# A change to a kernel

A Trainium2 kernel in raw Bass. Each change is traced through the code before it is run; then its result is given, and at the end why.

## The inputs

From the reference program:

~~~python
kernel_name = 'mk_conv_attn_hybrid_d2_conv_nhwc768_r2_c5be90'
~~~

The reference program's inputs, by name, type and shape:

~~~text
x: float32 [4, 32, 32, 384]
L0_conv_in_proj_w: float32 [384, 384]
L0_conv_conv_w: float32 [192, 1, 3, 3]
L0_conv_conv_b: float32 [192]
L0_conv_x_proj_w: float32 [4, 56, 192]
L0_conv_dt_projs_w: float32 [4, 192, 24]
L0_conv_dt_projs_b: float32 [4, 192]
L0_conv_A_logs: float32 [768, 16]
L0_conv_Ds: float32 [768]
L0_conv_out_norm_g: float32 [192]
L0_conv_out_norm_b: float32 [192]
L0_conv_out_proj_w: float32 [384, 192]
L1_attn_w_qkv: float32 [384, 1152]
L1_attn_b_qkv: float32 [1152]
L1_attn_w_proj: float32 [384, 384]
L1_attn_b_proj: float32 [384]
L1_ffn_router_w: float32 [384, 8]
L1_ffn_w1: float32 [8, 384, 1536]
L1_ffn_b1: float32 [8, 1536]
L1_ffn_w2: float32 [8, 1536, 384]
L1_ffn_b2: float32 [8, 384]
~~~

## The kernel

This version passes the check below. Parts that the changes do not touch are left out, as marked.

~~~python
from contextlib import ExitStack
import concourse.bass as bass
from concourse import mybir
ALU = mybir.AluOpType
ACT = mybir.ActivationFunctionType
AX = mybir.AxisListType
F32 = mybir.dt.float32
BF16 = mybir.dt.bfloat16
U32 = mybir.dt.uint32
B, HW, C, DI, N, R, K = 4, 32, 384, 192, 16, 24, 4
S = HW * HW
T = B * S
P = 128
CT = C // P
H2 = P // 2
J = DI // H2
NP = B // 2
NQ = NP * 2 * J
OJ = 2 * J
PART = 3
DR = 2 * R
SR = 2 * N
BR = PART * SR
UN = 2 * N
HALF = S // 2
HALVES = 2 * OJ
FETCH_AT = 11
RING = 8
DRING = 2
HRING = 8
LAG = 5
GROUP = 3
LEAD = 4
XRING = 5
PADW = HW + 2
TAPS, PE_TAPS = 9, 4
FILLS = 3 * J
IN_P = 2 * J
MADE = 4
NT = T // P
TB = S // P
NH = 12
HD = C // NH
E, M = 8, 1536
MT = M // P
CAP = T // E
CPT = CAP // P
GRP = 32
A_LOG_MAX = 84.0
DROPPED = 100000.0
CW = C + 2
CL = C + E
CA = CL + E
TURN_AT = 1
class Count:
    def __init__(self, eng, sem):
        self.eng, self.sem, self.base, self.n, self.loop, self.per = eng, sem, 0, 0, None, 0
    def enter(self, i, per):
        self.base, self.n, self.loop, self.per = self.base + self.n, 0, i, per
    def leave(self, trips):
        assert self.n == self.per, (self.n, self.per)
        self.base, self.n, self.loop = self.base + self.per * trips, 0, None
    def step(self, ins):
        ins.then_inc(self.sem, 1)
        self.n += 1
        v = self.base + self.n
        return v if self.loop is None else self.loop * self.per + v
    def link(self, ins):
        self.eng.wait_ge(self.sem, self.step(ins))
def pool_units(u):
    return u // GROUP
POOL_UNITS = list(range(GROUP - 1, UN, GROUP))
VEC_UNITS = UN - len(POOL_UNITS)
assert VEC_UNITS % DRING == 0
FILL_ORDER = [("in", im, j) for im in range(2) for j in range(J)] + [("conv", 0, j) for j in range(J)]
FILL_ORDER += [("in", 2, 0), ("x", 0, 0), ("in", 2, 1), ("x", 0, 1), ("in", 2, 2), ("x", 0, 2), ("in", 3, 0),
               ("x", 0, 3), ("in", 3, 1), ("in", 3, 2)]
FILL_ORDER += [("conv", 1, j) for j in range(J)] + [("x", 1, k) for k in range(K)]
def emptied(what, a, j):
    return (a // 2 * FILLS + a % 2 * J if what == "in" else a * FILLS + IN_P) + j
def half_of(p, i):
# ... lines 82 to 92 stand in the diff
        self.arena, self.at, self.end = arena, start, end
    def take(self, *dims, dtype=F32, rows=P):
        n = 1
        for d in dims:
            n *= d
        cols = n // 2 if dtype == BF16 else n
        assert self.at + cols <= self.end, (self.at, cols, self.end)
        v = self.arena[0:rows, self.at:self.at + cols]
        self.at += cols
        if dtype != F32:
            v = v.bitcast(dtype)
        if len(dims) > 1:
            names = [f"d{i}" for i in range(len(dims))]
            v = v.rearrange(f"p ({' '.join(names)}) -> p {' '.join(names)}", **dict(zip(names[1:], dims[1:])))
        return v
def hybrid_block_kernel(nc, a, out):
    with ExitStack() as ctx:
        def sem(name):
            return ctx.enter_context(nc.semaphore(name))
        bc_dram = nc.dram_tensor("bc_parts", (2 * NP, BR, 2, 2, S), BF16, kind="Internal").ap()
        dl_dram = nc.dram_tensor("delta", (2 * NQ, P, S), F32, kind="Internal").ap()
        du_dram = nc.dram_tensor("delta_x", (2 * NQ, P, S), F32, kind="Internal").ap()
        b_dram = nc.dram_tensor("b_rows", (2 * NP, 2, SR, S), F32, kind="Internal").ap()
        z_dram = nc.dram_tensor("z_scratch", (NP, P, J, S), F32, kind="Internal").ap()
        slot_in = nc.dram_tensor("slot_in", (E * CAP, CW), F32, kind="Internal").ap()
        tok_dram = nc.dram_tensor("tokens", (T, C), F32, kind="Internal").ap()
        COLS = 53200
        arena = ctx.enter_context(nc.sbuf_tensor("arena", [P, COLS], F32))
        ALWAYS = 3700
        XY = ALWAYS + NQ * S
        BCD = XY + 8 * S
        PRO = XY + 12 * S
        always = Region(arena, 0, ALWAYS)
        ident, ones = always.take(P), always.take(P)
        eps_col = always.take(1)
        a_neg = always.take(OJ, 2, N)
        dt_bias = always.take(OJ, 2, 1)
        d_sum = always.take(OJ, 1)
        d_two = always.take(2, OJ)
        conv_b, norm_g, norm_b = always.take(J), always.take(J), always.take(J)
        b1_col, bq_col = always.take(E, MT), always.take(CT)
        sel_lhs = always.take(N, P, dtype=BF16)
        dt_w = always.take(OJ, 2, P)
        xy = Region(arena, ALWAYS, XY).take(NQ, S)
        rb = Region(arena, XY, BCD)
        bc = rb.take(2, 2, 2, S, dtype=BF16)
        dlt, dux = rb.take(2, S), rb.take(2, S)
        ra = Region(arena, XY, PRO)
        xt = ra.take(2, CT, S)
        w_in, conv_w = ra.take(CT, 2, J, P), ra.take(J, TAPS)
        gn_sel, gn_back = ra.take(CT, GRP), ra.take(CT, P)
        bst, mv, chan = ra.take(B, CT, 2, 6), ra.take(B, CT, 2), ra.take(B, CT, 2)
        gst, gaff, caff = ra.take(B, 4), ra.take(B, 2), ra.take(B, CT, 2)
        xproj_w = ra.take(K, J, P)
        rest = ra.take(S)
        rw = Region(arena, PRO, COLS)
        z_sb, xpad, conv_diag = rw.take(J, S), rw.take(J, PADW, PADW), rw.take(J, PE_TAPS, P)
        tap_sum = rw.take(2, S)
        parts = rw.take(2, PART, S, dtype=BF16)
        rows = rw.take(2, S)
        MAKE = rw.at
        d_mk, u_mk = rw.take(MADE, S), rw.take(MADE, S)
        xt_far = Region(arena, MAKE, MAKE + 2 * CT * S).take(2, CT, S)
        blank = Region(arena, MAKE + 2 * CT * S, MAKE + 2 * MADE * S).take(CPT, CW)
        BLANK_FROM = 2 * CT - MADE
        w_mk = [xy[:, NQ - 2:NQ], tap_sum]
# ... lines 159 to 164 stand in the diff
        r4 = Region(arena, R4, COLS)
        z4, yt, yg, rst4 = r4.take(2, J, HALF), r4.take(2, J, HALF), r4.take(2, J, HALF), r4.take(HALF)
        KEPT = COLS - P - J * C - P
        w_out, mean_w = Region(arena, KEPT, COLS).take(J, C), Region(arena, KEPT + J * C, COLS).take(P)
        x2 = Region(arena, XY - NT * CW, XY).take(NT, CW)
        r5 = Region(arena, R4 + CT * M, COLS)
        xn5, xnT = r5.take(2, C + 1), r5.take(2, CT, S)
        w_kv, w_qT, w_p = r5.take(CT, 2 * C), r5.take(CT, C), r5.take(CT, CL)
        bkv, head_mask, rt_w = r5.take(2, C), r5.take(C), r5.take(CT, E)
        gram, w_row = r5.take(CT, CL), r5.take(C)
        bd, w_eff = r5.take(CT, P), r5.take(CT, CA)
        m_sb, xk = gram, w_eff[:, :, 0:C]
        wp_T, bq_all = xnT[:, 1].rearrange("p t s -> p (t s)")[:, 0:CT * 4 * P].rearrange("p (c r) -> p c r", c=CT), r5.take(CT, P)
        brow, bproj, col_sum = r5.take(CL), r5.take(CL), r5.take(E)
        bst5, mv5, rstd5 = r5.take(TB, 6), r5.take(TB, 2), r5.take(TB, 1)
        logit, hot, cpos, rank8 = (r5.take(NT, E) for _ in range(4))
        lg, tdif, tstd = r5.take(TB, 2 * E), r5.take(TB), r5.take(NT)
        tot, run, first_off, base = r5.take(E, TB), r5.take(E, TB), r5.take(E, TB), r5.take(E)
        tri = r5.take(P)
        pos, keep = r5.take(NT), r5.take(NT)
        assert r5.at <= KEPT and MAKE + 2 * MADE * S <= KEPT and r4.at <= R4 + CT * M + 2 * (C + 1) + 2 * CT * S
        rg = always
        mx, esum, best = (rg.take(NT) for _ in range(3))
        gate, slot_s, token = rg.take(NT), rg.take(NT, dtype=U32), rg.take(NT, dtype=U32)
        tstat, trstd, tbst, tmv = rg.take(NT, 2), rg.take(NT, 1), rg.take(4, 6), rg.take(4, 2)
        assert rg.at <= XY - NT * CW
        w1 = [Region(arena, R4, R4 + CT * M).take(CT, M), None]
        r6y = Region(arena, ALWAYS, XY)
        w1[1] = r6y.take(CT, M)
        w2 = [None, r6y.take(MT, C)]
        b2_bc = r6y.take(E, C)
        r6 = Region(arena, R4 + CT * M, COLS)
        w2[0] = r6.take(MT, C)
        xe, xeT, h_sb = r6.take(CPT, CW), r6.take(2, CT, CAP), r6.take(MT, CAP)
        y_pre, yo, res = r6.take(2, C), r6.take(CPT, C), r6.take(CPT, C)
        to_row, from_row = r6.take(2, CPT, dtype=U32), r6.take(2, CPT, dtype=U32)
        g_slot = r6.take(2, CPT)
        ps = ctx.enter_context(nc.psum_tensor("ps", [P, 8, 512], F32))
        def pair_of_banks(b):
            return ps[:, b:b + 2, :].rearrange("p b c -> p (b c)")
        FILL_PS = [pair_of_banks(0), pair_of_banks(2)]
        DT_PS = [pair_of_banks(4), pair_of_banks(6)]
        def fill_slot(what, a, j):
            return FILL_PS[FILL_ORDER.index((what, a, j)) % 2]
        B_PS = [pair_of_banks(0), pair_of_banks(2)]
        C_PS, Y_PS = pair_of_banks(4), pair_of_banks(6)
        OP_PAIR, OP_BACK, OP_SEEN = (2, 4, 6, 4), (8, 4, 8, 4), 8
        def op_bank(i, r):
            return OP_PAIR[i] + r
        GRAM_PS = (2, 3)
        SYM_PS, ROW_PS, XK_PS, VK_PS, M_PS, BROW_PS, CUM_PS, WE_PS = 4, 5, (6, 7, 4), 5, (6, 7, 4), 5, 6, (7, 4, 5)
        def attend_bank(i):
            return 4 + (i + 2) % 4
        ld_c, ld_gn, ld_in = sem("ld_consts"), sem("ld_group_sums"), sem("ld_w_in")
        ld_x, ld_far = [sem("ld_x0"), sem("ld_x1")], [sem("ld_far0"), sem("ld_far1")]
        zs_ok, z_st = sem("z_gated"), sem("z_stored")
        token_ok = sem("token_numbers")
        pool_set, dve_c = sem("pool_set"), sem("dve_chain")
        a_cut, a_exp, setup = sem("a_clamped"), sem("a_exp"), sem("dve_setup")
        chan_ok, grp_ok, gaff_ok, caff_ok, xn_ok = (sem(n) for n in ("channel_stats", "group_sums", "group_affine", "channel_affine", "xn_ready"))
# ... lines 225 to 228 left out
        ab_ok, dm_st = sem("abs_ready"), [sem(f"delta_stored{i}") for i in range(MADE)]
        dl_ld, du_ld = [sem("delta_in0"), sem("delta_in1")], [sem("delta_x_in0"), sem("delta_x_in1")]
        rows_ok, rows_st, in_ok = sem("rows_copied"), [sem("rows_stored0"), sem("rows_stored1")], sem("input_on_pool")
        b_ld = [sem(f"b_row{i}") for i in range(XRING)]
# ... lines 233 to 235 left out
        b_ok, c_ok, c_free, dec_ok = (sem(n) for n in ("b_spread", "c_spread", "c_copied", "decay_ready"))
        p1_ok, sc_ok, p2_ok, ya_ok, yev_ok = (sem(n) for n in ("input_ready", "scanned", "readout_ready", "y_added", "y_evacuated"))
# ... lines 238 to 270 left out
        def _(sp):
# ... lines 272 to 278 left out
            for dst, name in CONSTS:
                sp.dma_start(dst, a[name]).then_inc(ld_c, 16)
# ... lines 281 to 293 left out
            def store_parts(p, k):
                o, dr, x = k % 2, k // 2, p * K + k
                sp.wait_ge(split_ok, 2 * x + 2)
                for part in range(PART):
                    for m in range(2):
                        sp.dma_start(bc_dram[p * 2 + o, part * SR:part * SR + SR, dr, m],
                                     parts[H2 + m * SR:H2 + m * SR + SR, k % 2, part]).then_inc(bc_st[k % 2], 16)
                sp.wait_ge(rows_ok, x + 1)
                sp.dma_start(b_dram[p * 2 + o, dr], rows[H2:H2 + SR, k % 2]).then_inc(rows_st[k % 2], 16)
            def store_delta(p, i):
                k, j, q, dr = half_of(p, i)
                m = p * HALVES + i
                sp.wait_ge(d_ok, m + 1)
                sp.dma_start(dl_dram[q * 2 + dr], d_mk[:, m % MADE]).then_inc(dm_st[m % MADE], 16)
                sp.wait_ge(du_ok, m + 1)
                sp.dma_start(du_dram[q * 2 + dr], u_mk[:, m % MADE]).then_inc(dm_st[m % MADE], 16)
            def load_bc(po):
                sp.dma_start(bc[0:BR, po % 2], bc_dram[po]).then_inc(bc_ld, 16)
            def load_delta(q, dr):
                sp.dma_start(dlt[:, dr], dl_dram[q * 2 + dr]).then_inc(dl_ld[dr], 16)
                sp.dma_start(dux[:, dr], du_dram[q * 2 + dr]).then_inc(du_ld[dr], 16)
            for p in range(NP):
                store_z(p)
                store_parts(p, 0)
                for i in range(HALVES):
# ... lines 319 to 321 left out
                if p == 0:
# ... lines 323 to 325 left out
                    for i in range(MADE):
                        sp.wait_ge(dm_st[i], HALVES // MADE * 32)
# ... lines 328 to 331 left out
            def b_row(q, u):
                dr, n = divmod(u, N)
                x = q * len(POOL_UNITS) + pool_units(u)
                if x >= XRING:
                    old_q, old = divmod(x - XRING, len(POOL_UNITS))
                    sp.wait_ge(sc_ok, old_q * UN + POOL_UNITS[old] + 3)
                for im in range(2):
                    sp.dma_start(xin[H2 * im:H2 * im + H2, x % XRING],
                                 b_dram[q // J, dr, im * N + n].partition_broadcast(H2)).then_inc(b_ld[x % XRING], 16)
            sp.wait_ge(z_st, 32 * NP)
            for k in range(2):
                sp.wait_ge(bc_st[k], K * NP // 2 * PLACED)
                sp.wait_ge(rows_st[k], K * NP // 2 * 16)
            for i in range(MADE):
                sp.wait_ge(dm_st[i], NP * HALVES // MADE * 32)
            for U in range(NQ * UN):
                if U % N == FETCH_AT and N <= U < (2 * NQ - 1) * N:
                    half = U // N + 1
                    sp.wait_ge(sc_ok, U - FETCH_AT + 2)
                    load_delta(half // 2, half % 2)
                if U % UN in POOL_UNITS:
                    b_row(U // UN, U % UN)
                if U % (J * UN) == N and J * UN <= U < 3 * J * UN:
                    sp.wait_ge(c_ok, U - N)
                    load_bc(U // (J * UN) + 1)
# ... lines 357 to 363 left out
            for dst, name in ((w_kv, "w_kv"), (w_qT, "w_qT"), (w_p[:, :, 0:C], "w_p"), (bkv, "b_kv"), (head_mask, "head_mask"),
                              (rt_w, "router_w"), (rank8, "rank"), (tri, "tri")):
                sp.dma_start(dst, a[name]).then_inc(ld5, 16)
            sp.dma_start(bproj[:, 0:C], a["b_proj"].rearrange("one c -> (one c)").partition_broadcast(P)).then_inc(ld5, 16)
            for c in range(2, 2 * NP):
# ... lines 369 to 403 left out
        def _(pool):
# ... lines 405 to 414 left out
            for p in range(NP):
                for j in range(J):
                    by_columns(p, j)
            def make_input(q, u):
                dr, x = u // N, pool_units(u)
                pool.wait_ge(du_ld[dr], q * 16 + 16)
                pool.wait_ge(b_ld[x % XRING], q * (32 * len(POOL_UNITS) // XRING) + 32 * (x // XRING + 1))
                nc.gpsimd.tensor_tensor(xin[:, x % XRING], xin[:, x % XRING], dux[:, dr], ALU.mult).then_inc(in_ok, 1)
            def read_outs(q, last):
                for u in range(0, UN, 2):
                    dr, n = divmod(u, N)
                    U = q * UN + u
                    for ahead in (u + LEAD, u + LEAD + 1):
                        if ahead < UN:
                            if ahead in POOL_UNITS:
                                make_input(q, ahead)
                        elif not last and ahead - UN in POOL_UNITS:
                            make_input(q + 1, ahead - UN)
                    pool.wait_ge(sc_ok, U + 4)
                    pool.wait_ge(c_free, U + 3)
                    h, c = u % HRING, u % RING
                    nc.gpsimd.tensor_tensor(hst[:, h:h + 2], hst[:, h:h + 2], c_sb[:, c:c + 2], ALU.mult).then_inc(p2_ok, 2)
            for u in range(LEAD):
                if u in POOL_UNITS:
# ... lines 439 to 454 left out
            for c in range(2 * NP):
# ... lines 456 to 493 left out
        def _(act):
# ... lines 495 to 501 left out
            def in_proj_out(im, j):
                p, r = divmod(im, 2)
                slot = fill_slot("in", im, j)
                lo, zlo = H2 * r, H2 * (1 - r)
                act.wait_ge(ip_ok, emptied("in", im, j) + 1)
                nc.scalar.activation(xpad[lo:lo + H2, j, 1:1 + HW, 1:1 + HW],
                                     slot[lo:lo + H2].rearrange("p (h w) -> p h w", w=HW), ACT.Copy).then_inc(xh_ok, 1)
                if p:
                    act.wait_ge(z_st, 32 * p)
                nc.scalar.activation(z_sb[zlo:zlo + H2, j], slot[zlo:zlo + H2], ACT.Copy).then_inc(ev_free, 1)
# ... lines 512 to 518 left out
            def split_hi(p, k):
# ... lines 520 to 525 left out
                slot = fill_slot("x", p, k)
                nc.scalar.activation(rows[0:H2 + SR, k % 2], slot[0:H2 + SR], ACT.Copy).then_inc(rows_ok, 1)
                nc.scalar.activation(parts[H2:P, k % 2, 0], slot[H2:P], ACT.Copy).then_inc(hi_ok, 1)
# ... lines 529 to 531 left out
            def dt_out(p, i):
                k, j, q, dr = half_of(p, i)
                m = p * HALVES + i
                bias = dt_bias[:, q % OJ, dr, :]
                act.wait_ge(dt_ok, m + 1)
                if m >= MADE:
                    act.wait_ge(dm_st[m % MADE], m // MADE * 32)
                elif m == BLANK_FROM:
                    act.wait_ge(zero_st, 16 * E)
                nc.scalar.activation(u_mk[:, m % MADE], DT_PS[m % 2], ACT.Abs, bias=bias).then_inc(ab_ok, 1)
                nc.scalar.activation(d_mk[:, m % MADE], DT_PS[m % 2], ACT.Identity, bias=bias).then_inc(dtev_ok, 1)
            def exp_abs(p, i):
                m = p * HALVES + i
                act.wait_ge(ab_ok, m + 1)
                nc.scalar.activation(u_mk[:, m % MADE], u_mk[:, m % MADE], ACT.Exp, scale=-1.0).then_inc(u_ok, 1)
            def one_more(p, i):
                m = p * HALVES + i
                act.wait_ge(u_ok, m + 1)
                if m >= 2:
                    act.wait_ge(pd_ok, m - 1)
                nc.scalar.activation(w_mk[p][:, m % 2], u_mk[:, m % MADE], ACT.Identity, bias=ones[:, 0:1]).then_inc(w_ok, 1)
            def log_w(p, i):
                m = p * HALVES + i
                act.wait_ge(lost_ok, m + 1)
                nc.scalar.activation(w_mk[p][:, m % 2], w_mk[p][:, m % 2], ACT.Ln).then_inc(ln_ok, 1)
            group_std(0)
            in_proj_out(0, 0)
            group_std(1)
            in_proj_out(0, 1)
            in_proj_out(0, 2)
            in_proj_out(1, 0)
            group_std(2)
            in_proj_out(1, 1)
            in_proj_out(1, 2)
            group_std(3)
            act.wait_ge(ld_c, LD_C)
            silu_z(0)
            for p in range(NP):
                for j in range(J):
                    conv_out(p, j)
                if p:
                    silu_z(p)
                nc.scalar.preload_act_table_set("natural_log_exp_and_others")
                if p == 0:
                    act.wait_ge(a_cut, 1)
                    nc.scalar.activation(a_neg, a_neg, ACT.Exp).then_inc(a_exp, 1)
                    in_proj_out(2, 0)
                split_hi(p, 0)
                if p == 0:
                    in_proj_out(2, 1)
                split_mid(p, 0)
                for s in range(HALVES + 1):
                    if s < HALVES:
                        dt_out(p, s)
                        exp_abs(p, s)
                        if s % 2 == 0:
                            one_more(p, s)
                    if s >= 1:
                        log_w(p, s - 1)
                    k, n = s // J + 1, s // J + 2
                    if k < K and s % J == 0:
                        split_hi(p, k)
                    if k < K and s % J == 1:
                        split_mid(p, k)
                    if p == 0 and s % J == 1:
                        in_proj_out(2 + n // J, n % J)
            def skip_weights(q):
                nc.scalar.activation(d_diag, ident, ACT.Identity, scale=d_sum[:, q % OJ, :]).then_inc(diag_ok, 1)
            def evacuate_y(q):
                act.wait_ge(ya_ok, q * UN + (UN + HRING))
                nc.scalar.activation(xy[:, q, :], Y_PS, ACT.Copy).then_inc(yev_ok, 1)
            def units(q, first, last):
                for u in range(UN):
                    dr, n = divmod(u, N)
                    U = q * UN + u
                    if n == 0:
                        act.wait_ge(dl_ld[dr], q * 16 + 16)
# ... lines 609 to 616 stand in the diff
                    nc.scalar.activation(dst, dlt[:, dr], ACT.Exp,
                                         scale=a_neg[:, q % OJ, dr, n:n + 1]).then_inc(dec_ok, 1)
                    act.wait_ge(c_ok, U + 1)
                    act.wait_ge(p2_ok, U + 1)
                    nc.scalar.activation(c_sb[:, u % RING], C_PS, ACT.Copy).then_inc(c_free, 1)
            act.wait_ge(z_st, 32 * NP)
            act.wait_ge(pd_ok, NP * HALVES)
            act.wait_ge(split_ok, 2 * K * NP)
            act.wait_ge(setup, 2)
            skip_weights(0)
            units(0, True, False)
            with nc.scalar.Fori(1, NQ - 1) as q:
                units(q, False, False)
            units(NQ - 1, False, True)
            evacuate_y(NQ - 1)
            for c in range(2 * NP):
                for j in range(J):
                    act.wait_ge(yc_ok, c * J + (j + 1))
                    if c >= 2:
                        act.wait_ge(op_ok, (c - 1) * 8)
                    nc.scalar.activation(yg[:, c % 2, j], yt[:, c % 2, j], ACT.Square).then_inc(sq_ok, 1)
                act.wait_ge(var_ok, c + 1)
                act.wait_ge(yn_ok, c * J)
                nc.scalar.activation(rst4, ps[:, 1, :], ACT.Ln, bias=eps_col).then_inc(ln4_ok, 1)
                act.wait_ge(ln4_ok, c + 1)
                nc.scalar.activation(rst4, rst4, ACT.Exp, scale=-0.5).then_inc(std_ok, 1)
            for p in range(NP):
                act.wait_ge(tvar_ok, p + 1)
                nc.scalar.activation(tstd[:, p * 2 * TB:(p + 1) * 2 * TB], tstat[:, p * 2 * TB:(p + 1) * 2 * TB, 1], ACT.Sqrt,
                                     bias=eps_col).then_inc(tstd_ok, 1)
            def turned(b, i):
                act.wait_ge(tp_ok, b * TB + (2 + i + 1))
                if b >= 2:
                    act.wait_ge(at_ok, 1 + (b - 1) * TB)
                elif b == 1:
                    act.wait_ge(wpr_ok, 1)
                nc.scalar.activation(xnT[:, b % 2, :, i * P:(i + 1) * P],
                                     ps[:, i % 2, 0:C].rearrange("p (t c) -> p t c", t=CT), ACT.Copy).then_inc(tpc_ok, 1)
            def gram_out(b):
                act.wait_ge(gr_ok, 2 + (b + 1) * TB)
                if b:
                    act.wait_ge(we_ok, b * (CT + 1))
                nc.scalar.activation(gram[:, 0, 0:C + 1], ps[:, GRAM_PS[0], 0:C + 1], ACT.Copy)
                nc.scalar.activation(gram[:, 1, P:C + 1], ps[:, GRAM_PS[1], 0:2 * P + 1], ACT.Copy)
                nc.scalar.activation(gram[:, 2, 2 * P:C + 1], ps[:, GRAM_PS[1], 2 * P + 1:C + 2], ACT.Copy).then_inc(gc_ok, 1)
            def mirror_out(b):
                act.wait_ge(sy_ok, b + 1)
                nc.scalar.activation(gram[:, 1, 0:P], ps[:, SYM_PS, 0:P], ACT.Copy)
                nc.scalar.activation(gram[:, 2, 0:2 * P], ps[:, SYM_PS, P:C], ACT.Copy).then_inc(gs_ok, 1)
            def m_out(b):
                for t in range(CT):
                    act.wait_ge(m_ok, b * CT + (t + 1))
                    ins = nc.scalar.activation(m_sb[:, t], ps[:, M_PS[t], 0:CL], ACT.Copy)
                ins.then_inc(mc_ok, 1)
            def weff_out(b):
                for cb in range(CT):
                    act.wait_ge(we_ok, b * (CT + 1) + (cb + 2))
                    ins = nc.scalar.activation(w_eff[:, cb, 0:CL], ps[:, WE_PS[cb], 0:CL], ACT.Copy)
                ins.then_inc(wec_ok, 1)
            def token_std(b, g):
                act.wait_ge(tvar_ok, NP + b * 2 + (g + 1))
# ... lines 678 to 716 left out
            def expert(e, s, first, last):
# ... lines 718 to 724 left out
                if not first:
# ... lines 726 to 740 left out
        def _(pe):
            pe.sem_inc(ya_ok, HRING)
# ... lines 743 to 757 left out
            def slot_free(what, a, j):
                f = FILL_ORDER.index((what, a, j))
                if f >= 2:
                    was, old, at = FILL_ORDER[f - 2]
                    if was == "x":
                        pe.wait_ge(split_ok, 2 * (old * K + at) + 1)
                    else:
                        pe.wait_ge(ev_free, emptied(was, old, at) + 1)
                return fill_slot(what, a, j)
            def in_proj(im, j):
# ... lines 768 to 770 left out
                slot = slot_free("in", im, j)
                for h in range(2):
                    for t in range(CT):
                        mm = pe.matmul(slot[:, h * 512:(h + 1) * 512], w_in[:, t, r, j],
                                       xt[:, r, t, h * 512:(h + 1) * 512], start=(t == 0), stop=(t == CT - 1))
                mm.then_inc(ip_ok, 1)
            def conv(p, j):
                slot = slot_free("conv", p, j)
                pe.wait_ge(xh_ok, p * IN_P + (J + j + 1))
                for h in range(2):
                    for tap in range(PE_TAPS):
                        dy, dx = divmod(tap, 3)
                        y0 = dy + h * (HW // 2)
                        mm = pe.matmul(slot[:, h * 512:(h + 1) * 512].rearrange("p (h w) -> p h w", w=HW),
# ... lines 785 to 787 left out
            def x_proj(p, k):
# ... lines 789 to 793 left out
                slot = slot_free("x", p, k)
                for h in range(2):
                    for j in range(J):
                        mm = pe.matmul(slot[:, h * 512:(h + 1) * 512], xproj_w[:, k, j],
# ... lines 798 to 800 left out
            def delta_product(p, i):
                k, j, q, dr = half_of(p, i)
                m = p * HALVES + i
# ... lines 804 to 808 left out
                for h in range(2):
                    mm = pe.matmul(DT_PS[m % 2][:, h * 512:(h + 1) * 512], dt_w[0:DR, q % OJ, dr],
# ... lines 811 to 813 left out
            group_back(0)
            pe.wait_ge(ld_in, 16)
            in_proj(0, 0)
            group_sums(1)
            in_proj(0, 1)
            group_back(1)
            in_proj(0, 2)
            in_proj(1, 0)
            group_sums(2)
            in_proj(1, 1)
            group_back(2)
            in_proj(1, 2)
            group_sums(3)
            pe.wait_ge(ld_c, LD_C)
            pe.wait_ge(setup, 1)
            for p in range(NP):
                for j in range(J):
                    conv(p, j)
                    if p == 0 and j == 0:
                        group_back(3)
                if p == 0:
                    in_proj(2, 0)
                x_proj(p, 0)
                if p == 0:
                    in_proj(2, 1)
                for s in range(HALVES):
                    delta_product(p, s)
                    k, n = s // J + 1, s // J + 2
                    if k < K and s % J == 0:
                        x_proj(p, k)
                    if p == 0 and s % J == 1:
                        in_proj(2 + n // J, n % J)
            def spread(q, u, m, dst):
                dr, n = divmod(u, N)
                for h in range(2):
                    mm = pe.matmul(dst[:, h * 512:(h + 1) * 512], sel_lhs[0:BR, n],
                                   bc[0:BR, q % OJ // J, dr, m, h * 512:(h + 1) * 512], start=True, stop=True)
                return mm
            def add_y(q, u):
                if u == 0 and not (isinstance(q, int) and q == 0):
                    pe.wait_ge(yev_ok, q)
                if u == 0:
                    pe.wait_ge(diag_ok, q + 1)
                    for h in range(2):
                        pe.matmul(Y_PS[:, h * 512:(h + 1) * 512], d_diag, xy[:, q, h * 512:(h + 1) * 512], start=True, stop=False)
                pe.wait_ge(p2_ok, q * UN + (u + 1 + RING))
                for h in range(2):
                    mm = pe.matmul(Y_PS[:, h * 512:(h + 1) * 512], ident, hst[:, u % HRING, h * 512:(h + 1) * 512],
                                   start=False, stop=(u == UN - 1))
                mm.then_inc(ya_ok, 1)
            def add_trailing_y(q, u, first):
                if u >= LAG:
                    add_y(q, u - LAG)
                elif not first:
                    add_y(q - 1, UN - LAG + u)
            def tile_steps(q, first, last):
                if not first and not last:
                    pe.wait_ge(bc_ld, 16 * ((q + 1) // J + 1))
                for u in range(UN):
                    dr, n = divmod(u, N)
# ... lines 874 to 881 stand in the diff
                    spread(q, u, 1, C_PS).then_inc(c_ok, 1)
                    if at:
                        add_trailing_y(q, u, first)
            pe.wait_ge(ev_free, NP * FILLS)
            pe.wait_ge(bc_ld, 2 * 16)
            pe.wait_ge(split_ok, 2 * K * NP)
            pe.wait_ge(rows_ok, K * NP)
            pe.wait_ge(dtev_ok, NP * HALVES)
            tile_steps(0, True, False)
            with nc.tensor.Fori(1, NQ - 1) as q:
                tile_steps(q, False, False)
            tile_steps(NQ - 1, False, True)
            for u in range(UN - LAG, UN):
                add_y(NQ - 1, u)
            pe.wait_ge(ld4, 32)
            def mean_sums(c):
                pe.wait_ge(yt_ok, c * J + J)
                pe.wait_ge(yc_ok, c * J)
                for j in range(J):
                    mm = pe.matmul(ps[:, 0, :], mean_w, yt[:, c % 2, j], start=(j == 0), stop=(j == J - 1))
                mm.then_inc(mean_ok, 1)
            def square_sums(c):
                pe.wait_ge(sq_ok, c * J + J)
                pe.wait_ge(ln4_ok, c)
                for j in range(J):
                    mm = pe.matmul(ps[:, 1, :], mean_w, yg[:, c % 2, j], start=(j == 0), stop=(j == J - 1))
                mm.then_inc(var_ok, 1)
            def out_proj(c, i):
                if i == 0:
                    pe.wait_ge(yg_ok, c * J + J)
                for r in range(2):
                    pe.wait_ge(ta_ok, c * 8 + (OP_SEEN + 2 * i + r + 1 - OP_BACK[i]))
                for j in range(J):
                    for r in range(2):
                        lo, hi = H2 * r, H2 * r + H2
                        mm = pe.matmul(ps[:, op_bank(i, r), 0:C], yg[lo:hi, c % 2, j, i * P:(i + 1) * P], w_out[lo:hi, j],
                                       start=(j == 0), stop=(j == J - 1))
                        if j == J - 1:
                            mm.then_inc(op_ok, 1)
            mean_sums(0)
            square_sums(0)
            for c in range(2 * NP):
                if c + 1 < 2 * NP:
                    mean_sums(c + 1)
                out_proj(c, 0)
                out_proj(c, 1)
                if c + 1 < 2 * NP:
                    square_sums(c + 1)
                out_proj(c, 2)
                out_proj(c, 3)
            pe.wait_ge(ld5, 16 * 9)
            pe.wait_ge(yc_ok, 2 * NP * J)
            pe.wait_ge(ln4_ok, 2 * NP)
            pe.wait_ge(ta_ok, OP_SEEN + NT - 6)
            def turn_w_p():
                pe.wait_ge(ta_ok, OP_SEEN + NT)
                for c in range(CT):
                    for t in range(CT):
                        pe.transpose(ps[:, 4 + c, t * P:(t + 1) * P], w_p[:, t, c * P:(c + 1) * P], ident)
# ... lines 941 to 951 left out
            def turn_and_gram(b, i):
# ... lines 953 to 959 left out
                x, first, final = xn5[:, i % 2], i == 0, i == TB - 1
                pe.matmul(ps[:, GRAM_PS[0], 0:C + 1], x[:, 0:P], x, start=first, stop=final)
                pe.matmul(ps[:, GRAM_PS[1], 0:2 * P + 1], x[:, P:2 * P], x[:, P:C + 1], start=first, stop=False, skip_group_check=True)
# ... lines 963 to 1027 left out
            for b in range(B):
# ... lines 1029 to 1045 left out
                for i in range(TB):
                    attend(b, i)
                    if ahead and i in (1, 3, 4, 5):
                        turn_and_gram(b + 1, (1, 3, 4, 5).index(i) + 4)
# ... lines 1050 to 1088 left out
        def _(dve):
            chain = Count(dve, dve_c)
            dve.sem_inc(sc_ok, 2)
# ... lines 1092 to 1140 left out
            def add_taps(p, j):
                slot = fill_slot("conv", p, j)
                dve.wait_ge(ip_ok, emptied("conv", p, j) + 1)
                nc.vector.tensor_tensor(slot, slot, tap_sum[:, (p * J + j) % 2], ALU.add).then_inc(conv_ok, 1)
# ... lines 1145 to 1153 left out
            def lost_part(p, i):
                m = p * HALVES + i
                u, w = u_mk[:, m % MADE], w_mk[p][:, m % 2]
# ... lines 1157 to 1164 left out
            def finish(p, i):
                k, j, q, dr = half_of(p, i)
                m = p * HALVES + i
                d, u = d_mk[:, m % MADE], u_mk[:, m % MADE]
                dve.wait_ge(ln_ok, m + 1)
                nc.vector.scalar_tensor_tensor(out=d, in0=d, scalar=0.0, in1=w_mk[p][:, m % 2],
                                               op0=ALU.max, op1=ALU.add).then_inc(pd_ok, 1)
                dve.wait_ge(pd_ok, m + 1)
                nc.vector.tensor_tensor(d, d, u, ALU.subtract).then_inc(d_ok, 1)
                if k == 1:
                    dve.wait_ge(xT_ok, (p + 1) * J)
                dve.wait_ge(d_ok, m + 1)
                nc.vector.tensor_tensor(u, d, xy[:, q, :], ALU.mult).then_inc(du_ok, 1)
            channel_sums(0, xt[:, 0], ld_x[0], 16)
            group_var(0)
            group_affine(0)
            channel_affine(0)
            normalise_x(0)
            channel_sums(1, xt[:, 1], ld_x[1], 16)
            group_var(1)
            group_affine(1)
            channel_affine(1)
            normalise_x(1)
            channel_sums(2, xt_far[:, 0], ld_far[0], 16)
            dve.wait_ge(ld_c, LD_C)
            nc.vector.tensor_scalar(a_neg, a_neg, A_LOG_MAX, None, ALU.min).then_inc(a_cut, 1)
            for j in range(J):
                for tap in range(PE_TAPS):
                    nc.vector.tensor_scalar(conv_diag[:, j, tap], ident, conv_w[:, j, tap:tap + 1], None, ALU.mult)
            nc.vector.tensor_tensor(d_sum.rearrange("p q one -> p (q one)"), d_two[:, 0], d_two[:, 1], ALU.add).then_inc(setup, 1)
            group_var(2)
            channel_sums(3, xt_far[:, 1], ld_far[1], 16)
            group_affine(2)
            taps(0, 0)
            channel_affine(2)
            group_var(3)
            group_affine(3)
            taps(0, 1)
            add_taps(0, 0)
            channel_affine(3)
            normalise_x(2)
            taps(0, 2)
            add_taps(0, 1)
            add_taps(0, 2)
            normalise_x(3)
            dve.wait_ge(a_exp, 1)
            nc.vector.tensor_scalar(a_neg, a_neg, -1.0, None, ALU.mult).then_inc(setup, 1)
            for p in range(NP):
                if p:
                    for j in range(J):
                        taps(p, j)
                        add_taps(p, j)
                split_rest(p, 0)
                split_lo(p, 0)
                for s in range(HALVES + 1):
                    if s < HALVES:
                        lost_part(p, s)
                    k = s // J + 1
                    if k < K and s % J == 0:
                        split_rest(p, k)
                    if s >= 1:
                        finish(p, s - 1)
# ... lines 1227 to 1233 stand in the diff
                dve.wait_ge(b_ok, seen)
# ... lines 1235 to 1246 stand in the diff
                if dr:
                    h, f, x = h[:, ::-1], f[:, ::-1], x[:, ::-1]
                nc.vector.tensor_tensor_scan(h, f, x, 0.0, ALU.mult, ALU.add).then_inc(sc_ok, 1)
            def scans(q):
                for g in range(0, UN, GROUP):
                    units = range(g, min(g + GROUP, UN))
                    for u in units:
                        if u not in POOL_UNITS:
                            input_of(q, u)
                    for u in units:
                        scan(q, u)
            for k in range(2):
                dve.wait_ge(bc_st[k], K * NP // 2 * PLACED)
                dve.wait_ge(rows_st[k], K * NP // 2 * 16)
            scans(0)
            with nc.vector.Fori(1, NQ - 1) as q:
                scans(q)
            scans(NQ - 1)
            def centre(c):
                dve.wait_ge(mean_ok, c + 1)
                for j in range(J):
                    nc.vector.tensor_tensor(yt[:, c % 2, j], yt[:, c % 2, j], ps[:, 0, :], ALU.subtract).then_inc(yc_ok, 1)
            def gate_y(c):
                dve.wait_ge(std_ok, c + 1)
                for j in range(J):
                    nc.vector.scalar_tensor_tensor(out=yt[:, c % 2, j], in0=yt[:, c % 2, j], scalar=norm_g[:, j:j + 1], in1=rst4,
                                                   op0=ALU.mult, op1=ALU.mult).then_inc(yn_ok, 1)
                dve.wait_ge(ld_z[c % 2], c // 2 * 16 + 16)
                for j in range(J):
                    dve.wait_ge(yn_ok, c * J + (j + 1))
                    nc.vector.scalar_tensor_tensor(out=yg[:, c % 2, j], in0=yt[:, c % 2, j], scalar=norm_b[:, j:j + 1], in1=z4[:, c % 2, j],
                                                   op0=ALU.add, op1=ALU.mult).then_inc(yg_ok, 1)
            def first_of(c):
                return (c // 2) * (2 * TB) + (c % 2) * 4
            def add_tokens(c, tiles):
                for i in tiles:
                    for r in range(2):
                        dve.wait_ge(op_ok, c * 8 + (2 * i + r + 1))
                        row = tok[:, first_of(c) + r * TB + i, :]
                        nc.vector.tensor_tensor(row, row, ps[:, op_bank(i, r), 0:C], ALU.add).then_inc(ta_ok, 1)
            def token_stats(c, tiles):
                lo, n = min(tiles), len(tiles)
                dve.wait_ge(ta_ok, c * 8 + (OP_SEEN + 2 * (lo + n)))
                settled(dve)
                for i in tiles:
                    for r in range(2):
                        ins = nc.vector.bn_stats(tbst[:, r * n + i - lo], tok[:, first_of(c) + r * TB + i, :])
                chain.link(ins)
                settled(dve)
                for r in range(2):
                    for i in tiles:
                        ins = nc.vector.bn_aggr(tstat[:, first_of(c) + r * TB + i, :], tbst[:, r * n + i - lo])
                chain.link(ins)
            def token_rsqrt(p):
                dve.sem_inc(tvar_ok, 1)
                dve.wait_ge(tstd_ok, p + 1)
                pair = slice(p * 2 * TB, (p + 1) * 2 * TB)
                chain.link(nc.vector.reciprocal(trstd.rearrange("p i s -> p (i s)")[:, pair], tstd[:, pair]))
            centre(0)
            gate_y(0)
            dve.wait_ge(ld_t, 16)
            for c in range(2 * NP):
                if c + 1 < 2 * NP:
# ... lines 1310 to 1313 left out
                if c + 1 < 2 * NP:
# ... lines 1315 to 1318 left out
            token_stats(2 * NP - 1, range(2, 4))
# ... lines 1320 to 1335 left out
            def keys_out(b):
                dve.wait_ge(xk_ok, b * (CT + 1) + 1)
                nc.vector.scalar_tensor_tensor(out=w_row[0:1], in0=bkv[0:1, 0], scalar=float(S), in1=ps[0:1, ROW_PS, 0:C],
# ... lines 1339 to 1369 left out
            def rsqrt(b, g):
                dve.wait_ge(tstd_ok, NP + b * 2 + (g + 1))
# ... lines 1372 to 1507 left out
def _layouts(i):
# ... lines 1509 to 1513 left out
    x = i["x"].reshape(B, S, C)
    d = {}
    d["xT"] = x.transpose(0, 2, 1).reshape(B, CT, P, S).transpose(0, 2, 1, 3)
# ... lines 1517 to 1524 left out
    for im in range(2):
        for m in range(2):
            at = H2 + m * SR + im * N
            big[im, :, :, :, at:at + N] = xp[:, R + m * N:R + (m + 1) * N].reshape(K, N, J, H2).transpose(3, 0, 2, 1)
# ... lines 1529 to 1536 left out
    d["a_logs"] = twice(i["L0_conv_A_logs"].reshape(K, J, H2, N)[order].transpose(3, 0, 2, 1, 4).reshape(H2, OJ, 2, N))
# ... lines 1538 to 1551 left out
    d["sel"] = ((row[:, None, None] % N == np.arange(N)[None, :, None])
                & (row[:, None, None] // N % 2 == np.arange(P)[None, None, :] // H2)).astype(f)
    d["sel"] = np.concatenate([d["sel"], np.zeros((P - BR, N, P), f)])
# ... lines 1555 to 1564 left out
def kernel(**inputs):
# ... lines 1566 to 1571 left out
    for name, v in _layouts({k: np.asarray(v) for k, v in inputs.items()}).items():
# ... lines 1573 to 1575 left out
        aps[name] = nc.dram_tensor(f"in_{name}", v.shape, dt, kind="ExternalInput").ap()
    out = nc.dram_tensor("out_0", (T, C), F32, kind="ExternalOutput").ap()
# ... lines 1578 to 1580 left out
~~~

## The check

Each version is built for the chip and then run in the instruction-level simulator with its race detector on. The run must end, and the outputs must be finite and agree with the reference within bounds. A version can fail by a data race, a semaphore race, a deadlock, NaN or inf, wrong values, a read of memory that it has not written, or a refusal by the build. The simulator fills memory that was never written with NaN and refuses most reads of bytes that still belong to an earlier tile. The race detector takes semaphore waits and drains, with what follows from them, as order. Queue order serves between TensorE's matmuls and transposes, except in the row-tile case below; on another engine it does not order a compute instruction's write after an earlier compute instruction's read, whatever the distance. It also counts as data races, when nothing orders them, two engines on one PSUM bank and 32-partition quadrant, reads included; two matmuls from different row tiles of one tiling mode into one bank and quadrant; and two Pool instructions in which different Q7 cores both read or both write the same 16 partitions, the cores being counted from each operand's start partition. A wait on an engine's compute instruction covers its earlier compute instructions. Most reads of SBUF or PSUM bytes last written under another tensor's name are refused, padding included.

## Change 1, to the kernel above

~~~diff
--- before.py
+++ after.py
@@ -82,11 +82,12 @@
     k, j = divmod(i, J)
     o, dr = k % 2, k // 2
     return k, j, p * OJ + o * J + j, dr
-def decay_slot(u):
-    return (u - pool_units(u)) % DRING
-def decay_before(u):
-    vec = [v for v in range(-UN, UN) if v % UN not in POOL_UNITS]
-    return vec[vec.index(u) - DRING]
+def turn_of(u):
+    return pool_units(u) if u in POOL_UNITS else u - pool_units(u)
+def two_before(u):
+    kind = [v for v in range(-UN, UN) if (v % UN in POOL_UNITS) == (u in POOL_UNITS)]
+    return kind[kind.index(u) - 2]
+assert len(POOL_UNITS) % 2 == 0
 assert len(POOL_UNITS) % XRING == 0
 class Region:
     def __init__(self, arena, start, end):
@@ -159,6 +160,8 @@
         rs = Region(arena, BCD, COLS)
         xin, decay = rs.take(XRING, S), rs.take(DRING, S)
         c_sb, hst = rs.take(RING, S), rs.take(HRING, S)
+        decay_p = rs.take(2, S)
+        assert rs.at <= COLS - P - J * C - P
         d_diag = Region(arena, COLS - P, COLS).take(P)
         tok = Region(arena, XY, XY + NT * C).take(NT, C)
         R4 = XY + NT * C
@@ -609,8 +612,11 @@
                     if u == LAG and not first:
                         evacuate_y(q - 1)
                         skip_weights(q)
-                    held = u - 2 if u in POOL_UNITS else decay_before(u)
-                    dst = B_PS[u % 2] if u in POOL_UNITS else decay[:, decay_slot(u)]
+                    if first and u == POOL_UNITS[0]:
+                        for i in range(MADE):
+                            act.wait_ge(dm_st[i], NP * HALVES // MADE * 32)
+                    held = two_before(u)
+                    dst = (decay_p if u in POOL_UNITS else decay)[:, turn_of(u) % 2]
                     if not (first and held < 0):
                         act.wait_ge(sc_ok, q * UN + (held + 3))
                         settled(act)
@@ -874,8 +880,9 @@
                     U = q * UN + u
                     at = u % GROUP
                     if u not in POOL_UNITS:
-                        pe.wait_ge(sc_ok, U + 1)
-                        spread(q, u, 0, B_PS[u % 2]).then_inc(b_ok, 1)
+                        if not (first and two_before(u) < 0):
+                            pe.wait_ge(sc_ok, q * UN + (two_before(u) + 3))
+                        spread(q, u, 0, B_PS[turn_of(u) % 2]).then_inc(b_ok, 1)
                     if at == 1:
                         add_trailing_y(q, u - 1, first)
                     pe.wait_ge(c_free, U + 1)
@@ -1227,7 +1234,7 @@
                     if k < K and s % J == 1:
                         split_lo(p, k)
             def input_of(q, u):
-                dr, x = u // N, B_PS[u % 2]
+                dr, x = u // N, B_PS[turn_of(u) % 2]
                 seen = q * VEC_UNITS + (u - pool_units(u) + 1)
                 if u % N == 0:
                     dve.wait_ge(du_ld[dr], q * 16 + 16)
@@ -1235,12 +1242,12 @@
                 nc.vector.tensor_tensor(x, x, dux[:, dr], ALU.mult).then_inc(p1_ok, 1)
             def scan(q, u):
                 dr, U = u // N, q * UN + u
-                h, slot = hst[:, u % HRING], B_PS[u % 2]
+                h = hst[:, u % HRING]
                 if u in POOL_UNITS:
-                    f, x = slot, xin[:, pool_units(u) % XRING]
+                    f, x = decay_p[:, turn_of(u) % 2], xin[:, pool_units(u) % XRING]
                     dve.wait_ge(in_ok, q * len(POOL_UNITS) + (pool_units(u) + 1))
                 else:
-                    f, x = decay[:, decay_slot(u)], slot
+                    f, x = decay[:, turn_of(u) % 2], B_PS[turn_of(u) % 2]
                     dve.wait_ge(p1_ok, q * VEC_UNITS + (u - pool_units(u) + 1))
                 dve.wait_ge(dec_ok, U + 1)
                 dve.wait_ge(ya_ok, U + 1)
~~~

### Trace

1. The diff, hunk by hunk.
- Helpers: `decay_slot` and `decay_before` go. `turn_of(u)` and `two_before(u)` arrive, with an assert on `len(POOL_UNITS)`.
- Memory: `decay_p = rs.take(2, S)` after `hst`, with an assert on `rs.at`.
- ScalarE `units`: a wait on the four `dm_st` at the first pool unit, a new `held`, and pool decays go to `decay_p` instead of `B_PS`.
- TensorE `tile_steps`: the wait `sc_ok, U + 1` becomes one on `two_before(u)`, skipped at first use. The bank pair is `B_PS[turn_of(u) % 2]`.
- VectorE `input_of` and `scan`: the same renumbering, and `f` for pool units is `decay_p`.

2. Numbering. `POOL_UNITS` is 2, 5, ..., 29, ten units, so vector units number 22. Vector turns: u=0→0, 1→1, 3→2, 4→3, 6→4, 30→20, 31→21. Pool turns: 2→0, 5→1, 29→9. Both counts are even, so parity continues across q. `two_before`: 0→-2, 1→-1, 3→0, 4→1, 6→3; pool 2→-6, 5→-3, 8→2. Unit -6 is 26 of the previous q, turn 8, slot 0, and unit 2 has slot 0. Each held unit is the previous user of its slot.

3. Does `+ 3` name the right scan? VectorE begins with `dve.sem_inc(sc_ok, 2)` and adds one per scan, so scan v of tile q ends at q*32+v+3. Unit 2 at q=1 waits for 29, which is tile 0 unit 26 (26+3). Unit 8 at q=0 waits for 5, which is scan 2. Unit 0 at q=1 waits on TensorE for 33, which is scan 30. The constants match. The offset -3 gives 29 or more for q≥1, so no wait value is negative; the code already forms `add_y(q - 1, ...)` from a loop register.

4. Space. XY = 3700+12288 = 15988 and BCD = 24180. `xin`, `decay`, `c_sb`, `hst` take 23*1024 columns, up to 47732; `decay_p` ends at 49780. The limit 53200-128-1152-128 is 51792. The 2012 spare columns are 8048 bytes. `w_out` begins at 51792 and `d_diag` at 53072, so neither is touched.

5. Who owned columns 47732..49780 before? PRO = 28276; `z_sb`, `xpad`, `conv_diag`, `tap_sum`, `parts`, `rows` end at 43520 = MAKE. `d_mk` ends at 47616 and `u_mk` at 51712. So `decay_p` lies on `u_mk` slots 0, 1 and 2. Their last readers are the DMAs of `store_delta`, each `.then_inc(dm_st[m % MADE], 16)`, two per m. There are 24 m, six per slot, 192 in all; the new wait asks for `NP * HALVES // MADE * 32` = 2*12//4*32 = 192. That is the full count, which the Trainium skill's DMA page gives as the point where all data has landed.

6. Do ScalarE's own earlier reads of `u_mk` and VectorE's accesses precede the write? The store waits `du_ok`, whose instruction follows `ln_ok`, which follows ScalarE's `one_more` and `Ln`. The 192 carries all of it. `blank` (49664..51208) and `xt_far` (to 49664) were used before `u_mk` was filled; the `zero_st` wait at `BLANK_FROM` guards the former. The guard stands at u=2, the first write of `decay_p`; unit 5 comes later on the same queue, behind the same wait.

7. Could that guard deadlock? SP issues every `store_delta` before its U loop; the stores need `d_ok` and `du_ok` from VectorE's prologue, which comes before its scans. Nothing printed makes them need ScalarE's unit 2. No cycle.

8. Who takes these columns afterwards? In `r5`, from 32884, `w_eff` spans 47550..48750, `bq_all` 48750..49134, `brow` to 49526 and `bproj` to 49918. The printed load of `bproj` could meet the scan of unit 29 (slot 1, 48756..49780). The waits in lines 357 to 363 are left out. However, the loop just before it loads `bkv` and `head_mask` at 44430..45582 with no wait inside it, and these fall mostly on `hst` slot 5 (44660..45684), last held by unit 29 and read by TensorE after `p2_ok`, hence after scan 29. The passing version must order that, and `bproj` follows on the same SP stream. The other new overlaps are written in the attention phase and after it, mostly in unprinted lines. `rank8` and `tri` lie above 49780.

9. The bank pairs. First trips: spreads 0 and 1 go to banks 0-1 and 2-3 without a `sc_ok` wait; the old waits asked for 1 and 2, which the initial increment already met. The prologue's users are closed by `ev_free`, `split_ok` and `rows_ok` before the tile. Spread 3 writes banks 0-1 after scan 0; spread 4 writes 2-3 after scan 1; spread 6 waits for 6, scan 3, the last reader of banks 0-1. Last trip: unit 30 is turn 20, pair 0, and 31 is pair 1, as before. ScalarE no longer touches banks 0-3 here.

10. Bank collision? While TensorE writes spread 6, VectorE can only be on pair 1 (units 4) or on unit 5, which is all SBUF. VectorE's in-place write in `input_of(6)` follows `b_ok`, which follows that spread, which follows scan 3. No pair of engines meets in one bank.

11. Progress within a group. VectorE runs `input_of(3)`, `input_of(4)`, then scans 3, 4, 5. Spreads 3 and 4 need scans 0 and 1, already issued ahead. The decay of 5 has no `sc_ok` wait in the first tile; that of 8 needs scan 2. TensorE still waits for `c_free`, ScalarE for `p2_ok`, Pool for `sc_ok, U + 4`: for u=2 this is scan 3. These waits did not tighten.

12. Waits lost with the old `sc_ok, U + 1`: did anything else lean on them? `hst` reads wait on `p2_ok`; `load_bc` waits `c_ok` 96 at U=112, and the B spread of unit 95 precedes its C spread on TensorE. `load_delta` at U=27 waits `sc_ok` 18, scan 15, whose `dec_ok` and `p1_ok` waits, with the `in_ok` wait of scan 14 before it, cover every reader of that half. None depended on the removed slack.

13. Operand legality. For pool units the scan reads `decay_p` and `xin`, both SBUF from partition 0, so they start in one quadrant and the hang described in the Trainium skill's VectorE page does not arise. Sharing the port with Pool costs time only. Reversed views apply to flat [P, S] slices, as with `decay`. Vector units keep one PSUM input. Each `decay_p` slot is written by the `Exp` before `dec_ok, U + 1` lets the scan read it.

14. Weighing. No fault was found. The riskiest new access is the first `Exp` into `decay_p` over `u_mk`; `act.wait_ge(dm_st[i], NP * HALVES // MADE * 32)` closes it. The remaining doubt is an unprinted writer of columns 47732..49780 during the scans. The forecast is a pass.

Verdict before the run: it passes the check (chance of passing: 88 in 100).

### Result

The version passed the check. It also gave the right result on a Trainium2 chip.

## Why change 1 passed

A near version failed with a data race:

~~~text
RaceCondition: Single-core race (core 0)
WRITE(arena) without proper synchronization with prior op READ(arena) that updates delta_stored0 to 192, but this WRITE only waited on delta_stored0 >= 160. The prior op is SDMA packets on HWDGE queue of SP (qSPDynamicHW) engines 0,1,2,3,4,5,6,7,8,9,10,11,12,13,14,15 (#140 on engine 0).
Prior Instruction I-262 :  SP DMACopy wait:S[delta_x_ready]>=21 out=[dt.float32@delta_x_set+2228224:[[1024, 128], [1, 1024]]] in=[dt.float32@arena_set+47616:[[53200, 128], [1, 1024]]] queue=qSPDynamicHW mode=Copy oob_is_err=True cce_op=AluOpType.bypass single_packet=False ant_dge_precooked=True  update:S[delta_stored0]+=16
[cut]
~~~

From that version to this one:

~~~diff
--- before.py
+++ after.py
@@ -613,4 +613,7 @@
                         evacuate_y(q - 1)
                         skip_weights(q)
+                    if first and u == POOL_UNITS[0]:
+                        for i in range(MADE):
+                            act.wait_ge(dm_st[i], NP * HALVES // MADE * 32)
                     held = two_before(u)
                     dst = (decay_p if u in POOL_UNITS else decay)[:, turn_of(u) % 2]
~~~

The version could most easily have broken where `decay_p` lies on memory of the previous phase. `decay_p` takes columns 47732 to 49780, and `u_mk` starts at 47616 with slots of 1024, so its slots 0, 1 and 2 are overlapped. Their last readers are the DMAs of `store_delta`, issued by SP.

The line that keeps this right is `act.wait_ge(dm_st[i], NP * HALVES // MADE * 32)`, placed before the first pool unit's `Exp`. It asks for 192, which is six m per slot times two DMAs times 16.

The near version lacks exactly that loop. Its message names a DMA reading arena at 47616 behind `delta_x_ready` >= 21. This is the `du_dram` store of m = 20 from `u_mk` slot 0, which lifts `delta_stored0` to 192. The unnamed writer had waited only for 160, the value that `dt_out` asks for at m = 20 (20 // 4 * 32). The writer is likely the `Exp` of unit 2 into `decay_p` slot 0.

The deciding rule is on the DMA skill page: only the full count shows that a DMA has finished. The message applies the same rule. At 160 the last pair of stores from the slot may still be in flight. Whether the near version would give wrong values on a chip was not run.

The trace in hindsight. Steps 5 and 6 decided it: the overlap 47732 to 49780 with `u_mk`, and the 192 that closes it. Their numbers recount correctly.

Step 6 has one false detail. It says the chain "follows ScalarE's `one_more` and `Ln`", but `one_more` is called only where `s % 2 == 0`, so the odd m of slot 1 have no such read on ScalarE. The `Exp` and `Ln` still order that slot.

Step 8 rested on left-out lines for the waits before the loads and for most of the later writers. Step 7 leaned on the partly printed store loop. The pass settles both doubts for the simulator, and the right result on the chip shows no harm there.

To carry over. When a new buffer is placed over memory of an earlier phase, work out its column range and wait, before the first write, for the full final count of every DMA that still reads those columns. An earlier wait on the same semaphore for a smaller count does not cover the last stores.
